# A change to a kernel

A Trainium2 kernel in Tile for eight cores. Each change is traced through the code before it is run; then its result is given, and at the end why.

## The inputs

From the reference program:

~~~python
kernel_name = 'mk_adj_resnorm_d1_adj_256_233329'
_drawn_inputs = setup_float32
def setup_float32(seed: int = 0):
    np.random.seed(seed)
    _w = jnp.asarray
    def _rec_inputs():
        import jax
        import jax.numpy as jnp
        _gk = jax.random.key(0)
        x = -0.0005207 + 1.001 * jax.random.normal(jax.random.fold_in(_gk, 1), (8, 2048, 256), jnp.float32)
        _a = jax.random.bernoulli(jax.random.fold_in(_gk, 2), 0.0078125, (8, 2048, 2048))
        _a = jnp.logical_or(_a, jnp.swapaxes(_a, -1, -2))
        _a = jnp.logical_or(_a, jnp.eye(2048, dtype=bool))
        _af = _a.astype(jnp.float32)
        _af = _af * jax.random.uniform(jax.random.fold_in(_gk, 3), (8, 2048, 2048), jnp.float32, 0.05, 1)
        adj = _af
        return x, adj
    x, adj = _rec_inputs()
    def _L0_gnn_setup():
        import math
        import jax, jax.numpy as jnp
        import numpy as np
        HIDDEN = 256
        HEADS = 8
        HEAD_DIM = HIDDEN // HEADS
        key = jax.random.key(0)
        ks = jax.random.split(key, 8)
        b, n = (2, 4096)
        node_state = jax.random.normal(ks[0], (b, n, HIDDEN), dtype=jnp.float32)
        adjacency = jax.random.uniform(ks[1], (b, n, n), dtype=jnp.float32)
        s = 1.0 / math.sqrt(HIDDEN)
        Wq = jax.random.uniform(ks[2], (HIDDEN, HIDDEN), jnp.float32, -s, s)
        Wk = jax.random.uniform(ks[3], (HIDDEN, HIDDEN), jnp.float32, -s, s)
        Wv = jax.random.uniform(ks[4], (HIDDEN, HIDDEN), jnp.float32, -s, s)
        Wo = jax.random.uniform(ks[5], (HIDDEN, HIDDEN), jnp.float32, -s, s)
        bo = jax.random.uniform(ks[6], (HIDDEN,), jnp.float32, -s, s)
        return {'node_state': node_state, 'adjacency': adjacency, 'Wq': Wq, 'Wk': Wk, 'Wv': Wv, 'Wo': Wo, 'bo': bo}
    _L0_gnn_all = _L0_gnn_setup()
    _L0_gnn_in = {k: v for k, v in _L0_gnn_all.items() if k in ('Wq', 'Wk', 'Wv', 'Wo', 'bo', )}
    del _L0_gnn_all
    return {
        "x": x,
        "adj": adj,
        "L0_gnn_Wq": _L0_gnn_in["Wq"],
        "L0_gnn_Wk": _L0_gnn_in["Wk"],
        "L0_gnn_Wv": _L0_gnn_in["Wv"],
        "L0_gnn_Wo": _L0_gnn_in["Wo"],
        "L0_gnn_bo": _L0_gnn_in["bo"],
    }
def setup_float32(seed=0):
    import zlib
    import numpy as np
    out = dict(_drawn_inputs(seed))
    spreads = {}
    factors = {}
    for name, (base, spread) in spreads.items():
        noise = np.random.default_rng([zlib.crc32(name.encode()), seed]).standard_normal(out[name].shape)
        drawn = base * np.exp(spread * noise) if base else spread * noise
        out[name] = jnp.asarray(drawn.astype(out[name].dtype))
    for name, factor in factors.items():
        out[name] = (out[name] * factor).astype(out[name].dtype)
    return out
def setup_inputs():
    return {k: jnp.asarray(v).astype(jnp.bfloat16) for k, v in setup_float32(0).items()}
~~~

## The kernel

This version passes the check below.

~~~python
from contextlib import ExitStack
import concourse.tile as tile
from concourse import bass, mybir
from concourse.masks import make_identity
F32 = mybir.dt.float32
BF16 = mybir.dt.bfloat16
ACTF = mybir.ActivationFunctionType
ALU = mybir.AluOpType
ENG = mybir.EngineType
N = 2048
D = 256
QB = 512
NCH = N // QB
NKB = 16
REC_LO, REC_HI = 2.0 ** -90, 2.0 ** 40
ADJ_HI = 2.0 ** 60
SCALE = 32.0 ** -0.5
GROUPS = [(0, 3), (3, 3), (6, 2)]
LAG = 4
LAG0 = 6
V_ACT = ()
EARLY = 18
SKIPS = ((5, 20), (9, 24), (13, 28))
NG = 18
BLOCKS = [(0, 0, 4), (1, 0, 4), (2, 0, 4), (3, 0, 2), (3, 2, 1), (3, 3, 1)]
LAST = len(BLOCKS) - 1
def input_shard_spec():
    b = ("core_a", "core_b", "hbm")
    return {"x": (b, None, None), "adj": (b, None, None)}
def kernel(tc: tile.TileContext, ins: dict, outs: list) -> None:
    nc = tc.nc
    x, adj = ins["x"], ins["adj"]
    out = outs[0]
    with ExitStack() as es:
        const = es.enter_context(tc.sbuf_pool(name="const", bufs=1))
        ms = es.enter_context(ExitStack())
        adjp = ms.enter_context(tc.sbuf_pool(name="adjp", bufs=2))
        pp = ms.enter_context(tc.sbuf_pool(name="pp", bufs=10))
        small = ms.enter_context(tc.sbuf_pool(name="small", bufs=2))
        pools = {}
        ident = const.tile([128, 128], BF16, name="ident")
        make_identity(nc, ident[:])
        V1 = const.tile([128, NKB, 8, 33], BF16, name="V1")
        nc.gpsimd.memset(V1[:, :, :, 32:33], 1.0)
        onesrow = const.tile([128, QB], BF16, name="onesrow")
        nc.vector.memset(onesrow[:], 1.0)
        bomat = const.tile([128, D], BF16, name="bomat")
        nc.gpsimd.memset(bomat[:], 0.0)
        eps = const.tile([128, 1], F32, name="eps")
        nc.gpsimd.memset(eps[:], 1e-5)
        eps6 = const.tile([128, 1], F32, name="eps6")
        nc.gpsimd.memset(eps6[:], 1e-6)
        RECS = const.tile([128, 16, 8, 1], F32, name="RECS")
        amax = const.tile([128, NCH, 8], F32, name="amax")
        good = const.tile([128, NG], BF16, name="good")
        flag = const.tile([1, 2], mybir.dt.int32, name="flag")
        xn = const.tile([128, NCH, 4, D], BF16, name="xn")
        wn = {}
        adjn = {}
        def load_x(c, eng=None):
            (eng or nc.sync).dma_start(out=xn[:, c, :, :], in_=x[0, c * QB:(c + 1) * QB, :].rearrange("(p t) c -> p t c", t=4))
        def load_w(nm):
            wn[nm] = const.tile([128, 2, D], BF16, name="wn" + nm)
            nc.sync.dma_start(out=wn[nm][:], in_=ins["L0_gnn_" + nm].rearrange("(a p) c -> p a c", p=128))
        def load_adj(qc, cs=range(4)):
            src = adj[0, qc * QB:(qc + 1) * QB, :].rearrange("(p t) k -> p t k", t=4)
            for c in cs:
                adjn[qc, c] = adjp.tile([128, 4, QB], BF16, name="adjn%d" % c, tag="adjn%d" % c)
                nc.sync.dma_start(out=adjn[qc, c][:], in_=src[:, :, c * QB:(c + 1) * QB])
        load_x(0, nc.scalar)
        load_w("Wq")
        load_w("Wk")
        load_x(1)
        load_w("Wv")
        load_adj(0, [0])
        load_x(2)
        load_adj(0, [1])
        load_x(3)
        load_adj(0, [2, 3])
        load_w("Wo")
        nc.sync.dma_start(out=bomat[0:1, :], in_=ins["L0_gnn_bo"][None, :])
        load_adj(1)
        wT = {}
        xT = const.tile([128, 2, N], BF16, name="xT")
        QT = [const.tile([128, N], BF16, name="QT%d" % g) for g in range(2)]
        KT = [const.tile([128, N], BF16, name="KT%d" % g) for g in range(2)]
        QZ = const.tile([128, 2, N], BF16, name="QZ")
        nc.gpsimd.memset(QZ[:], 0.0)
        adjT = {}
        step = [0, False]
        def copy(eng, dst, src):
            if eng == "act":
                nc.scalar.copy(dst, src)
            else:
                nc.vector.tensor_copy(out=dst, in_=src)
        def mtile(shape, dt):
            if step[1]:
                return pools["acc"].tile(shape, dt, name="acc", tag="acc")
            return pools["misc"].tile(shape, dt, name="m", tag="m")
        def weight_T(nm, eng="dve", ps=None):
            wT[nm] = const.tile([128, 2, D], BF16, name="wT" + nm)
            ps = mtile([128, 2 * QB], BF16) if ps is None else ps
            for a in range(2):
                for c in range(2):
                    nc.tensor.transpose(ps[:, c * D + a * 128: c * D + (a + 1) * 128], wn[nm][:, a, c * 128:(c + 1) * 128], ident[:])
            copy(eng, wT[nm][:].rearrange("p c d -> p (c d)"), ps[:, 0:QB])
        def x_T(c, eng="dve", ps=None):
            ps = mtile([128, 2 * QB], BF16) if ps is None else ps
            for a in range(2):
                for t in range(4):
                    nc.tensor.transpose(ps[:, a * QB + t * 128:a * QB + (t + 1) * 128], xn[:, c, t, a * 128:(a + 1) * 128], ident[:])
            copy(eng, xT[:, :, c * QB:(c + 1) * QB], ps[:].rearrange("p (a q) -> p a q", a=2))
        def proj_T(dst, nm, g, c, eng="dve", ps=None):
            ps = mtile([128, QB], F32) if ps is None else ps
            for a in range(2):
                nc.tensor.matmul(ps[:], wT[nm][:, a, g * 128:(g + 1) * 128], xT[:, a, c * QB:(c + 1) * QB],
                                 start=a == 0, stop=a == 1)
            copy(eng, dst[g][:, c * QB:(c + 1) * QB], ps[:])
            if dst is QT and g == 1:
                for j in range(2):
                    o = 64 + 32 * j
                    nc.sync.dma_start(out=QZ[o:o + 32, j, c * QB:(c + 1) * QB], in_=QT[1][o:o + 32, c * QB:(c + 1) * QB])
        def proj_V(g, c, eng="dve"):
            h0, nh = GROUPS[g]
            M = 32 * nh
            ps = mtile([128, 4, M], F32)
            for t in range(4):
                for a in range(2):
                    nc.tensor.matmul(ps[:, t, :], xT[:, a, c * QB + t * 128: c * QB + (t + 1) * 128],
                                     wT["Wv"][:, a, h0 * 32:h0 * 32 + M], start=a == 0, stop=a == 1)
            a = (V1[:, c * 4:c * 4 + 4, h0:h0 + nh, 0:32], ps[:].rearrange("p t (h d) -> p t h d", h=nh))
            if eng == "act":
                later.setdefault((step[0] + 1, "act"), []).append((0, copy, (eng,) + a))
            else:
                copy(eng, *a)
        def adj_T(qc, kp):
            if kp == 0:
                adjT[qc] = adjp.tile([128, NKB, QB], BF16, name="adjT")
            ps = mtile([128, 2, QB], BF16)
            for i in range(2):
                kb = kp * 2 + i
                c, t = kb // 4, kb % 4
                for qt in range(4):
                    nc.tensor.transpose(ps[:, i, qt * 128:(qt + 1) * 128],
                                        adjn[qc, c][:, qt, t:QB:4], ident[:])
            nc.vector.tensor_scalar(out=adjT[qc][:, kp * 2:kp * 2 + 2, :], in0=ps[:], scalar1=1e-6, scalar2=None,
                                    op0=ALU.add, op1=ALU.max, accum_out=amax[:, qc, kp:kp + 1])
        def warm(n):
            ps = mtile([128, QB], F32)
            for _ in range(n):
                nc.tensor.matmul(ps[:], onesrow[:, 0:128], onesrow[:], start=True, stop=True)
        slots = []
        first = {}
        for b, (c, t0, nt) in enumerate(BLOCKS):
            R = 4 // nt
            for g in range(3):
                first[b, g] = len(slots)
                slots += [(b, g, kb) for kb in range(0, NKB, R)]
        NS = len(slots)
        stile, ptile = {}, {}
        accs = {}
        attn_sb = {}
        def scores(i):
            b, g, kb = slots[i]
            c, t0, nt = BLOCKS[b]
            R, W = 4 // nt, nt * 128
            h0, nh = GROUPS[g]
            q0 = c * QB + t0 * 128
            s = pools["s"].tile([128, nh, R, W], F32, name="s", tag="s")
            for r in range(R):
                if g == 2:
                    for j in range(nh):
                        nc.tensor.matmul(s[:, j, r, :], KT[1][:, (kb + r) * 128:(kb + r + 1) * 128],
                                         QZ[:, j, q0:q0 + W], start=True, stop=True)
                    continue
                for j in range(nh):
                    f, o = (h0 + j) // 4, 32 * ((h0 + j) % 4)
                    nc.tensor.matmul(s[:, j, r, :], KT[f][o:o + 32, (kb + r) * 128:(kb + r + 1) * 128],
                                     QT[f][o:o + 32, q0:q0 + W], start=True, stop=True, tile_position=(o, 0))
            stile[i] = s
        def exp(i):
            b, g, kb = slots[i]
            nt = BLOCKS[b][2]
            nh = GROUPS[g][1]
            st = stile.pop(i)
            if i == NS - 1:
                ptile[i] = [pp.tile([128, nh, 2, nt * 128], BF16, name="p", tag="p") for _ in range(2)]
                for n, p in enumerate(ptile[i]):
                    nc.scalar.activation(p[:], st[:, :, 2 * n:2 * n + 2, :], ACTF.Exp, scale=SCALE)
                return
            p = pp.tile([128, nh, 4 // nt, nt * 128], BF16, name="p", tag="p")
            nc.scalar.activation(p[:].rearrange("p h r w -> p (h r w)"), st[:].rearrange("p h r w -> p (h r w)"),
                                 ACTF.Exp, scale=SCALE)
            ptile[i] = [p]
        def mult(i):
            b, g, kb = slots[i]
            c, t0, nt = BLOCKS[b]
            R, W = 4 // nt, nt * 128
            nh = GROUPS[g][1]
            R //= len(ptile[i])
            for n, p in enumerate(ptile[i]):
                k0 = kb + n * R
                a = adjT[c][:, k0:k0 + R, t0 * 128:t0 * 128 + W].unsqueeze(1).to_broadcast([128, nh, R, W])
                nc.vector.tensor_tensor(out=p[:], in0=p[:], in1=a, op=ALU.mult)
        def pv(i):
            b, g, kb = slots[i]
            nt = BLOCKS[b][2]
            R = 4 // nt
            h0, nh = GROUPS[g]
            hs, nhs, a = group_heads(b, g)
            if kb == 0 and h0 == hs:
                accs[b, a] = pools["misc" if b == LAST and g == 2 else "acc"].tile(
                    [128, nt, nhs, 33], F32, name="acc", tag="m" if b == LAST and g == 2 else "acc")
            acc = accs[b, a]
            ps = ptile.pop(i)
            for r in range(R):
                p, rp = ps[r * len(ps) // R], r % (R // len(ps))
                for j in range(nh):
                    for qt in range(nt):
                        nc.tensor.matmul(acc[:, qt, h0 - hs + j, :], p[:, j, rp, qt * 128:(qt + 1) * 128], V1[:, kb + r, h0 + j, :],
                                         start=(kb + r == 0 and h0 == hs and j == 0 and qt == 0), stop=kb + r == NKB - 1,
                                         skip_group_check=True)
        def group_heads(b, g):
            if b == LAST:
                return GROUPS[2] + (2,) if g == 2 else (0, 6, 0)
            return (0, 8, 0) if BLOCKS[b][2] == 1 else GROUPS[g] + (g,)
        def group_rec(b, g):
            c, t0, nt = BLOCKS[b]
            h0, nh, a = group_heads(b, g)
            nc.vector.reciprocal(RECS[:, c * 4 + t0:c * 4 + t0 + nt, h0:h0 + nh, :], accs[b, a][:, :, :, 32:33])
        def group_out(b, g):
            c, t0, nt = BLOCKS[b]
            h0, nh, a = group_heads(b, g)
            acc = accs.pop((b, a))
            if h0 == 0:
                attn_sb[b] = small.tile([128, nt, 8, 32], BF16, name="attn", tag="attn")
            rec = RECS[:, c * 4 + t0:c * 4 + t0 + nt, h0:h0 + nh, :]
            nc.vector.tensor_tensor(out=attn_sb[b][:, :, h0:h0 + nh, :], in0=acc[:, :, :, 0:32],
                                    in1=rec.to_broadcast([128, nt, nh, 32]), op=ALU.mult)
        def check_adj():
            ok = small.tile([128, NCH * 8], F32, name="oka", tag="oka")
            nc.vector.tensor_scalar(out=ok[:], in0=amax[:].rearrange("p c k -> p (c k)"), scalar1=ADJ_HI, scalar2=None, op0=ALU.is_le)
            nc.vector.tensor_reduce(out=good[:, 17:18], in_=ok[:], axis=mybir.AxisListType.X, op=ALU.min)
        def check_recs(t0, t1):
            n = (t1 - t0) * 8
            r = RECS[:, t0:t1, :, :].rearrange("p t h o -> p (t h o)")
            ok = small.tile([128, n], F32, name="ok", tag="ok")
            nc.vector.tensor_scalar(out=ok[:], in0=r, scalar1=REC_HI, scalar2=None, op0=ALU.is_le)
            both = good[:, 0:16] if n == 16 else ok[:]
            nc.vector.scalar_tensor_tensor(out=both, in0=r, scalar=REC_LO, in1=ok[:], op0=ALU.is_ge, op1=ALU.mult)
            if n > 16:
                nc.vector.tensor_reduce(out=good[:, 16:17], in_=ok[:], axis=mybir.AxisListType.X, op=ALU.min)
        attnT, ysb, mvs, rstds = {}, {}, {}, {}
        def attn_T(b):
            nt = BLOCKS[b][2]
            ps = mtile([128, 2, nt * 128], BF16)
            for t in range(nt):
                for a in range(2):
                    nc.tensor.transpose(ps[:, a, t * 128:(t + 1) * 128],
                                        attn_sb[b][:, t, a * 4:(a + 1) * 4, :].rearrange("p h d -> p (h d)"), ident[:])
            attnT[b] = small.tile([128, 2, nt * 128], BF16, name="attnT", tag="attnT")
            nc.vector.tensor_copy(out=attnT[b][:], in_=ps[:])
        def y_part(b, ts):
            c, t0, nt = BLOCKS[b]
            if b not in mvs:
                mvs[b] = small.tile([128, nt, 2], F32, name="mv", tag="mv")
                ysb[b] = small.tile([128, nt, D], F32, name="ysb", tag="ysb")
            ps = mtile([128, len(ts), D], F32)
            for n, t in enumerate(ts):
                nc.tensor.matmul(ps[:, n, :], ident[:], xn[:, c, t0 + t, :], start=True, stop=False)
                nc.tensor.matmul(ps[:, n, :], onesrow[:, 0:128], bomat[:], start=False, stop=False)
                for g in range(2):
                    nc.tensor.matmul(ps[:, n, :], attnT[b][:, g, t * 128:(t + 1) * 128], wT["Wo"][:, g, :],
                                     start=False, stop=g == 1)
            nc.vector.tensor_copy(out=ysb[b][:, ts[0]:ts[-1] + 1, :], in_=ps[:])
        sts = {}
        def ln_stats(b, t):
            sts[b, t] = small.tile([128, 6], F32, name="st", tag="st")
            nc.vector.bn_stats(out=sts[b, t][:], in_=ysb[b][:, t, :])
        def ln_aggr(b, t):
            nc.vector.bn_aggr(out=mvs[b][:, t, :], in_=sts.pop((b, t))[:])
        def ln_rstd(b):
            nt = BLOCKS[b][2]
            lnv = small.tile([128, nt], F32, name="lnv", tag="lnv")
            rstds[b] = small.tile([128, nt], F32, name="rstd", tag="rstd")
            nc.scalar.activation(lnv[:], mvs[b][:, :, 1], ACTF.Ln, bias=eps[:])
            nc.scalar.activation(rstds[b][:], lnv[:], ACTF.Exp, scale=-0.5)
        ress = {}
        def ln_apply(b, t):
            c, t0, nt = BLOCKS[b]
            if b not in ress:
                ress[b] = small.tile([128, nt * D + NG * (b == len(BLOCKS) - 1)], BF16, name="res", tag="res")
            res = ress[b]
            if b < len(BLOCKS) - 1:
                nc.vector.tensor_scalar(out=res[:, t * D:(t + 1) * D], in0=ysb[b][:, t, :], scalar1=mvs[b][:, t, 0:1],
                                        scalar2=rstds[b][:, t:t + 1], op0=ALU.subtract, op1=ALU.mult)
            else:
                yc = pp.tile([128, D], F32, name="yc", tag="p")
                nc.vector.tensor_scalar(out=yc[:], in0=ysb[b][:, t, :], scalar1=mvs[b][:, t, 0:1], scalar2=None, op0=ALU.subtract)
                nc.vector.tensor_scalar(out=res[:, 0:D], in0=yc[:], scalar1=rstds[b][:, t:t + 1], scalar2=None, op0=ALU.mult)
            if t < nt - 1:
                return
            last = b == len(BLOCKS) - 1
            W = nt * D + NG * last
            ev = adjp.tile([128, 8, W], BF16, name="every", tag="every")
            parts = [slice(0, 64), slice(64, 128)] if last else [slice(0, 128)]
            with tc.collective(replica_groups=[list(range(8))], shared_outs=[ev[:]], sems=len(parts)) as cc:
                for ps, recv in zip(parts, cc.sems):
                    cc.remote_dma_broadcast_einops(ev[ps], res[ps], remote_sem=recv, repeat="R p f -> S p R f")
                for ps, recv in zip(parts, cc.sems):
                    cc.wait_inc(recv, 16, acquire=[ev[ps]])
            for h, ps in enumerate(parts):
                dst = out[:, c * QB:(c + 1) * QB, :].rearrange("r (p t) c -> p r t c", t=4)[ps]
                eng = nc.scalar if h else nc.sync
                if nt == 1:
                    eng.dma_start(out=dst[:, :, t0, :], in_=ev[ps, :, 0:D])
                else:
                    for r in range(8):
                        eng.dma_start(out=dst[:, r, t0:t0 + nt, :], in_=ev[:, r, :].rearrange("p (t c) -> p t c", t=nt))
            if last:
                nc.vector.tensor_reduce(out=flag[0:1, 0:1], in_=ev[0:1, :, D:D + NG], axis=mybir.AxisListType.XY, op=ALU.min)
        tasks = []
        later = {}
        def task(due, ready, cost, fn, *a):
            tasks.append([due, ready, len(tasks), cost, fn, a])
        for c in range(1, 4):
            if c > 1:
                task(4 * c - 4, 0, 650, x_T, c)
                task(4 * c - 3, 0, 650, proj_T, KT, "Wk", 0, c)
        def vtask(due, cost, g, c, on_act):
            task(due, 0, 0 if on_act else cost, proj_V, g, c, "act" if on_act else "dve")
        for c in range(4):
            vtask(4 * c + LAG0 - 1, 600, 0, c, c in V_ACT)
        for kp in range(1, 8):
            task(2 * kp + sum(u <= 2 * kp + n for n, (u, v) in enumerate(SKIPS)), 0, 650, adj_T, 0, kp)
        f = first[0, 1]
        task(f - 5, 0, 650, proj_T, QT, "Wq", 1, 0)
        for c in range(4):
            task(f + 4 * c - (5 if c == 0 else 4), 0, 650, proj_T, KT, "Wk", 1, c)
            vtask(f + 4 * c + LAG - 2, 600, 1, c, False)
            vtask(first[0, 2] + 4 * c + LAG - 2, 450, 2, c, False)
        task(first[1, 0], 20, 480, weight_T, "Wo")
        for b in range(1, 4):
            c = BLOCKS[b][0]
            f = first[b, 0]
            for kp in range(8):
                R = 4 // BLOCKS[b][2]
                task(f + 2 * kp // R - 1, first[b - 1, 0] + LAG + 2, 610, adj_T, c, kp)
            for g in range(2):
                task(first[b, g] - 4, first[b - 1, 0] + LAG + 2, 610, proj_T, QT, "Wq", g, c)
        eng3 = {ENG.PE, ENG.Activation, ENG.DVE}
        with tc.manual_schedule(engines=eng3):
            nc.scalar.preload_act_table_set("natural_log_exp_and_others")
            with tc.psum_pool(name="pro", bufs=1) as pro:
                bank = {}
                for n in ("Wq", "xa", "xb", "Wk", "Qa", "Qb", "K", "K2"):
                    dt = F32 if n[0] in "QK" else BF16
                    bank[n] = pro.tile([128, QB if dt == F32 else 2 * QB], dt, name="pro_" + n)
                def fill(n):
                    for _ in range(n):
                        nc.tensor.matmul(bank["K2"][:], onesrow[:, 0:128], onesrow[:], start=True, stop=True)
                def proj_cols(dst, nm, n, c0, c1, eng):
                    ps = bank[n]
                    for a in range(2):
                        nc.tensor.matmul(ps[:, 0:c1 - c0], wT[nm][:, a, 0:128], xT[:, a, c0:c1], start=a == 0, stop=a == 1)
                    copy(eng, dst[0][:, c0:c1], ps[:, 0:c1 - c0])
                fill(4)
                weight_T("Wq", "act", bank["Wq"])
                for a in range(2):
                    for t in range(4):
                        nc.tensor.transpose(bank["x" + "ab"[a]][:, t * 128:(t + 1) * 128], xn[:, 0, t, a * 128:(a + 1) * 128], ident[:])
                    copy("dve", xT[:, a, 0:QB], bank["x" + "ab"[a]][:, 0:QB])
                weight_T("Wk", "act", bank["Wk"])
                proj_cols(QT, "Wq", "Qa", 0, 256, "dve")
                proj_cols(QT, "Wq", "Qb", 256, 512, "act")
                proj_cols(KT, "Wk", "K", 0, 128, "act")
                proj_cols(KT, "Wk", "K2", 128, 512, "dve")
                x_T(1, "dve", bank["Wk"])
            pools["s"] = ms.enter_context(tc.tile_pool(name="sps", bufs=2, space=bass.MemoryType.PSUM, reuse_waits="tile"))
            pools["acc"] = ms.enter_context(tc.tile_pool(name="acc", bufs=1, space=bass.MemoryType.PSUM, reuse_waits="tile"))
            pools["misc"] = ms.enter_context(tc.tile_pool(name="misc", bufs=1, space=bass.MemoryType.PSUM, reuse_waits="tile"))
            scores(0)
            adj_T(0, 0)
            step[1] = True
            weight_T("Wv")
            step[1] = False
            scores(1)
            proj_T(KT, "Wk", 0, 1)
            aT = None
            def tail_T(a):
                ps = pools["s"].tile([128, 128], BF16, name="s", tag="s")
                nc.tensor.transpose(ps[:], attn_sb[LAST][:, 0, a * 4:(a + 1) * 4, :].rearrange("p h d -> p (h d)"), ident[:])
                return ps
            npv = nm = 0
            lag = [{0: (LAG0,LAG0,LAG), 5: (LAG, 3, 2)}.get(b, (LAG,) * 3)[g] for b, g, kb in slots]
            credit = 0
            short = [any(g == 2 for b, g, kb in slots[i + 1:i + (3 if slots[i][1] == 1 else 2)]) for i in range(NS)] + [False] * (LAG + 2)
            avail = [0]
            for v in short:
                avail.append(avail[-1] + (not v))
            def work(i):
                nonlocal credit
                did = 0
                while True:
                    ready = sorted(t for t in tasks if t[1] <= i)
                    if not ready:
                        break
                    press = any(avail[max(t[0], i)] - avail[i] < m + 1 for m, t in enumerate(ready))
                    if not press and short[i]:
                        break
                    if did and ready[0][0] > i:
                        break
                    if not did and not press and credit < ready[0][3] and i >= EARLY or did == 2:
                        break
                    step[1] = did == 1 and i <= LAG0 - 2
                    t = ready[0]
                    tasks.remove(t)
                    t[4](*t[5])
                    credit -= t[3]
                    did += 1
                    step[1] = False
                    if t[4] in (attn_T, y_part):
                        b = t[5][0]
                        nt = BLOCKS[b][2]
                        h = 0
                        if t[4] is y_part:
                            ts = t[5][1]
                            h = ts[-1] + 1
                            for u in ts:
                                later.setdefault((i + 1 + u - ts[0], "pre"), []).append((335, ln_stats, (b, u)))
                                later.setdefault((i + 1 + u - ts[0], "dve"), []).append((75, ln_aggr, (b, u)))
                        if h < nt:
                            task(i + (12 if b < 2 else 1), i + (2 if b < 2 else 1), 300, y_part, b, list(range(nt))[h:h + 1])
                        else:
                            q = i + (4 if b < 4 else 3)
                            later.setdefault((q, "act"), []).append((0, ln_rstd, (b,)))
                            for u in range(nt):
                                later.setdefault((q + (b < 4) + u, "dve"), []).append((340, ln_apply, (b, u)))
                return did
            later[first[4, 0], "dve"] = [(200, check_adj, ())]
            later[first[LAST, 0] - 3, "dve"] = [(400, check_recs, (0, 14))]
            for i in range(NS + LAG + 2):
                step[0] = i
                if i < NS:
                    exp(i)
                    credit = min(max(credit, -800) + (462 if GROUPS[slots[i][1]][1] == 3 else 150), 1000)
                for cost, fn, a in later.pop((i, "act"), []):
                    fn(*a)
                if i + 2 < NS:
                    scores(i + 2)
                for cost, fn, a in later.pop((i, "pre"), []):
                    fn(*a)
                    credit -= cost
                if i < EARLY:
                    did = work(i)
                    if i < LAG0 and did < 2:
                        step[1] = True
                        warm(1)
                        step[1] = False
                n = i + 1 - len([v for v in SKIPS if v[0] <= i < v[1]])
                while nm < min(n, NS):
                    mult(nm)
                    nm += 1
                for cost, fn, a in later.pop((i, "dve"), []):
                    fn(*a)
                    credit -= cost
                if i >= EARLY:
                    did = work(i)
                n = 0
                while npv < NS and n < 2 + (npv >= first[4, 0]):
                    k = npv
                    b, g, kb = slots[k]
                    nt = BLOCKS[b][2]
                    if i < k + lag[k] or nm <= k or kb == 0 and not (nt == 1 and g) and (accs or n == 0 and k > 0 and i == k + lag[k] and i < NS):
                        break
                    pv(k)
                    npv += 1
                    n += 1
                    c, t0, nt = BLOCKS[b]
                    if kb == NKB - 4 // nt and sum(group_heads(b, g)[:2]) == sum(GROUPS[g]):
                        e = i + 1
                        later.setdefault((e, "dve" if b == LAST else "pre"), []).append((40 * nt, group_rec, (b, g)))
                        later.setdefault((e, "dve"), []).append((125 * nt, group_out, (b, g)))
                        if g == 2 and b < len(BLOCKS) - 1:
                            task(e + (12 if b < 2 else 1), e + (2 if b < 2 else 1), 150 * nt, attn_T, b)
                        break
                if i == NS + 1:
                    aT = [pp.tile([128, 128], BF16, name="aT", tag="p") for a in range(2)]
                    ps0 = tail_T(0)
                    y = pools["acc"].tile([128, 1, D], F32, name="acc", tag="acc")
                    nc.tensor.matmul(y[:, 0, :], ident[:], xn[:, BLOCKS[LAST][0], BLOCKS[LAST][1], :], start=True, stop=False)
                    nc.tensor.matmul(y[:, 0, :], onesrow[:, 0:128], bomat[:], start=False, stop=False)
                for qc, f in ((2, first[1, 0] - 2), (3, first[2, 0] - 2)):
                    if i == f:
                        load_adj(qc)
                if not did and i < NS and not short[i] and i < NS - 2:
                    warm(2)
            assert not tasks and not later, (tasks, later)
            b = len(BLOCKS) - 1
            ps1 = tail_T(1)
            nc.vector.tensor_copy(out=aT[0][:], in_=ps0[:])
            nc.tensor.matmul(y[:, 0, :], aT[0][:], wT["Wo"][:, 0, :], start=False, stop=False)
            nc.vector.tensor_copy(out=aT[1][:], in_=ps1[:])
            check_recs(14, 16)
            nc.tensor.matmul(y[:, 0, :], aT[1][:], wT["Wo"][:, 1, :], start=False, stop=True)
            ysb[b] = y
            mvs[b] = small.tile([128, 1, 2], F32, name="mv", tag="mv")
            cnt = pools["misc"].tile([128, NG], F32, name="m", tag="m")
            nc.tensor.matmul(cnt[:], onesrow[:, 0:128], good[:], start=True, stop=True)
            ln_stats(b, 0)
            ress[b] = small.tile([128, D + NG], BF16, name="res", tag="res")
            nc.vector.tensor_copy(out=ress[b][:, D:D + NG], in_=cnt[:])
            ln_aggr(b, 0)
            ln_rstd(b)
            ln_apply(b, 0)
        safe = nc.values_load(flag[0:1, 0:1], min_val=0, max_val=128)
        ms.close()
        with tc.If(safe < 128):
            true_max(tc, nc, const, adj, out, dict(QT=QT, KT=KT, V1=V1, wTo=wT["Wo"], xn=xn, ident=ident,
                                                   onesrow=onesrow, bomat=bomat, eps=eps, eps6=eps6))
def true_max(tc, nc, const, adj, out, T):
    QT, KT, V1, xn, ident = T["QT"], T["KT"], T["V1"], T["xn"], T["ident"]
    with ExitStack() as es:
        big = es.enter_context(tc.sbuf_pool(name="tm_big", bufs=1))
        sb = es.enter_context(tc.sbuf_pool(name="tm_sb", bufs=2))
        ps_s = es.enter_context(tc.psum_pool(name="tm_s", bufs=1))
        ps_t = es.enter_context(tc.psum_pool(name="tm_t", bufs=2))
        ps_a = es.enter_context(tc.psum_pool(name="tm_a", bufs=1))
        fin = big.tile([128, NCH, 4 * D], BF16, name="fin")
        fin_t = fin[:].rearrange("p c (t d) -> p (c t) d", t=4)
        xn_t = xn[:].rearrange("p c t d -> p (c t) d")
        adj_c = adj[0].rearrange("(c p t) k -> c t p k", c=NCH, t=4)
        dram = es.enter_context(tc.tile_pool(name="tm_dram", bufs=1, space=bass.MemoryType.DRAM))
        qd = dram.tile([D, N], BF16, name="qd")
        kd = dram.tile([D, N], BF16, name="kd")
        for f in range(2):
            nc.sync.dma_start(out=qd[f * 128:(f + 1) * 128, :], in_=QT[f][:])
            nc.sync.dma_start(out=kd[f * 128:(f + 1) * 128, :], in_=KT[f][:])
        with tc.For_i(0, NKB) as i:
            adj_i = adj_c[bass.ds(i // 4, 1), bass.ds(i % 4, 1), :, :].rearrange("c t p k -> p (c t k)")
            an = sb.tile([128, N], BF16, name="an")
            nc.sync.dma_start(out=an[:], in_=adj_i)
            la = sb.tile([128, N], F32, name="la")
            nc.scalar.activation(la[:].rearrange("p (c t q) -> p c t q", c=4, t=4),
                                 an[:].rearrange("p (c q t) -> p c t q", c=4, t=4), ACTF.Ln, bias=T["eps6"][:])
            at = sb.tile([128, 8, 32], BF16, name="at")
            with tc.For_i(0, 8) as h:
                qh = sb.tile([32, 128], BF16, name="qh")
                kh = sb.tile([32, N], BF16, name="kh")
                vh = sb.tile([128, NKB, 33], BF16, name="vh")
                nc.sync.dma_start(out=qh[:], in_=qd[bass.ds(h * 32, 32), bass.ds(i * 128, 128)])
                nc.sync.dma_start(out=kh[:], in_=kd[bass.ds(h * 32, 32), :])
                nc.vector.tensor_copy(out=vh[:], in_=V1[:, :, bass.ds(h, 1), :].rearrange("p k o d -> p k (o d)"))
                s = ps_s.tile([128, N], F32, name="s")
                for n in range(4):
                    nc.tensor.matmul(s[:, n * QB:(n + 1) * QB], qh[:], kh[:, n * QB:(n + 1) * QB],
                                     start=True, stop=True, tile_position=(0, 0))
                z = sb.tile([128, N], F32, name="z")
                nc.vector.scalar_tensor_tensor(out=z[:], in0=s[:], scalar=SCALE, in1=la[:], op0=ALU.mult, op1=ALU.add)
                mx = sb.tile([128, 2], F32, name="mx")
                nc.vector.tensor_reduce(out=mx[:, 0:1], in_=z[:], axis=mybir.AxisListType.X, op=ALU.max)
                nc.vector.tensor_scalar(out=mx[:, 1:2], in0=mx[:, 0:1], scalar1=-1.0, scalar2=None, op0=ALU.mult)
                p = sb.tile([128, N], BF16, name="p")
                nc.scalar.activation(p[:], z[:], ACTF.Exp, bias=mx[:, 1:2])
                pT = sb.tile([128, NKB, 128], BF16, name="pT")
                for half in range(2):
                    tp = ps_t.tile([128, 8, 128], BF16, name="tp")
                    for k in range(8):
                        kb = half * 8 + k
                        nc.tensor.transpose(tp[:, k, :], p[:, kb * 128:(kb + 1) * 128], ident[:])
                    nc.vector.tensor_copy(out=pT[:, half * 8:half * 8 + 8, :], in_=tp[:])
                acc = ps_a.tile([128, 33], F32, name="acc")
                for kb in range(NKB):
                    nc.tensor.matmul(acc[:], pT[:, kb, :], vh[:, kb, :], start=kb == 0, stop=kb == NKB - 1)
                rec = sb.tile([128, 1], F32, name="rec")
                nc.vector.reciprocal(rec[:], acc[:, 32:33])
                nc.vector.tensor_scalar(out=at[:, bass.ds(h, 1), :].rearrange("p o d -> p (o d)"), in0=acc[:, 0:32], scalar1=rec[:], scalar2=None, op0=ALU.mult)
            tp = ps_t.tile([128, 2, 128], BF16, name="tp")
            aT = sb.tile([128, 2, 128], BF16, name="aT")
            for a in range(2):
                nc.tensor.transpose(tp[:, a, :], at[:, a * 4:(a + 1) * 4, :].rearrange("p h d -> p (h d)"), ident[:])
            nc.vector.tensor_copy(out=aT[:], in_=tp[:])
            xr = sb.tile([128, D], BF16, name="xr")
            nc.vector.tensor_copy(out=xr[:], in_=xn_t[:, bass.ds(i, 1), :].rearrange("p o c -> p (o c)"))
            y = ps_a.tile([128, D], F32, name="y")
            for g in range(2):
                nc.tensor.matmul(y[:], aT[:, g, :], T["wTo"][:, g, :], start=g == 0, stop=False)
            nc.tensor.matmul(y[:], ident[:], xr[:], start=False, stop=False)
            nc.tensor.matmul(y[:], T["onesrow"][:, 0:128], T["bomat"][:], start=False, stop=True)
            st = sb.tile([128, 6], F32, name="st")
            mv = sb.tile([128, 2], F32, name="mv")
            nc.vector.bn_stats(out=st[:], in_=y[:])
            nc.vector.bn_aggr(out=mv[:], in_=st[:])
            rs = sb.tile([128, 2], F32, name="rs")
            nc.scalar.activation(rs[:, 0:1], mv[:, 1:2], ACTF.Ln, bias=T["eps"][:])
            nc.scalar.activation(rs[:, 1:2], rs[:, 0:1], ACTF.Exp, scale=-0.5)
            nc.vector.tensor_scalar(out=fin_t[:, bass.ds(i, 1), :].rearrange("p o c -> p (o c)"), in0=y[:],
                                    scalar1=mv[:, 0:1], scalar2=rs[:, 1:2], op0=ALU.subtract, op1=ALU.mult)
        for c in range(NCH):
            ev = big.tile([128, 8, 4 * D], BF16, name="tm_ev%d" % c)
            with tc.collective(replica_groups=[list(range(8))], shared_outs=[ev[:]], sems=1) as cc:
                (recv,) = cc.sems
                cc.remote_dma_broadcast_einops(ev[:], fin[:, c, :], remote_sem=recv, repeat="R p f -> S p R f")
                cc.wait_inc(recv, 16, acquire=[ev[:]])
            for r in range(8):
                nc.sync.dma_start(out=out[r, c * QB:(c + 1) * QB, :].rearrange("(p t) c -> p t c", t=4),
                                  in_=ev[:, r, :].rearrange("p (t c) -> p t c", t=4))
~~~

## The check

Each version is built for the chip and then run in the instruction-level simulator with its race detector on. The run must end, and the outputs must be finite and agree with the reference within bounds. A version can fail by a data race, a semaphore race, a deadlock, NaN or inf, wrong values, a read of memory that it has not written, or a refusal by the build. The simulator fills memory that was never written with NaN and refuses most reads of bytes that still belong to an earlier tile. Tile gives a tile its slot at its first write; tiles of one tag take their slots in the order in which the code first writes them, while other ready work may be reordered; a deadlock over slots is found when the kernel is built. The race detector takes semaphore waits and drains, with what follows from them, as order. Queue order serves between TensorE's matmuls and transposes, except in the row-tile case below; on another engine it does not order a compute instruction's write after an earlier compute instruction's read, whatever the distance. It also counts as data races, when nothing orders them, two engines on one PSUM bank and 32-partition quadrant, reads included; two matmuls from different row tiles of one tiling mode into one bank and quadrant; and two Pool instructions in which different Q7 cores both read or both write the same 16 partitions, the cores being counted from each operand's start partition. A wait on an engine's compute instruction covers its earlier compute instructions. Most reads of SBUF or PSUM bytes last written under another tensor's name are refused, padding included.

## Change 1, to the kernel above

~~~diff
--- before.py
+++ after.py
@@ -17,10 +17,10 @@
 SCALE = 32.0 ** -0.5
 GROUPS = [(0, 3), (3, 3), (6, 2)]
 LAG = 4
-LAG0 = 6
-V_ACT = ()
-EARLY = 18
-SKIPS = ((5, 20), (9, 24), (13, 28))
+LAG0 = 4
+V_ACT = (1, 2)
+EARLY = 6
+SKIPS = ()
 NG = 18
 BLOCKS = [(0, 0, 4), (1, 0, 4), (2, 0, 4), (3, 0, 2), (3, 2, 1), (3, 3, 1)]
 LAST = len(BLOCKS) - 1
@@ -332,11 +332,12 @@
         for c in range(4):
             vtask(4 * c + LAG0 - 1, 600, 0, c, c in V_ACT)
         for kp in range(1, 8):
-            task(2 * kp + sum(u <= 2 * kp + n for n, (u, v) in enumerate(SKIPS)), 0, 650, adj_T, 0, kp)
+            m = 2 * kp + sum(u <= 2 * kp + n for n, (u, v) in enumerate(SKIPS))
+            task(m - (m >= EARLY), 0, 650, adj_T, 0, kp)
         f = first[0, 1]
-        task(f - 5, 0, 650, proj_T, QT, "Wq", 1, 0)
+        task(f - 4, 0, 650, proj_T, QT, "Wq", 1, 0)
         for c in range(4):
-            task(f + 4 * c - (5 if c == 0 else 4), 0, 650, proj_T, KT, "Wk", 1, c)
+            task(f + 4 * c - (4 if c == 0 else 4), 0, 650, proj_T, KT, "Wk", 1, c)
             vtask(f + 4 * c + LAG - 2, 600, 1, c, False)
             vtask(first[0, 2] + 4 * c + LAG - 2, 450, 2, c, False)
         task(first[1, 0], 20, 480, weight_T, "Wo")
~~~

### Trace

1. The diff, hunk by hunk.
   - Constants: `LAG0` 6→4 (pv delay in block 0, V due dates, which early work uses tag "acc"), `V_ACT` ()→(1, 2) (two V copies move from Vector to Scalar), `EARLY` 18→6 (when `work` precedes `mult`), `SKIPS` emptied (mult no longer held back).
   - adj_T tasks: the due slot becomes m, or m-1 when m >= 6. This touches `adjT[0]`.
   - `proj_T(QT, g=1)` and the first `proj_T(KT, g=1)`: due at f-4 instead of f-5. These touch QT[1], KT[1] and QZ.

2. Due dates, with first[0,1]=16 and first[0,2]=32. x_T(2) 4, K c2 5, x_T(3) 8, K c3 9. V group 0: 3, 7, 11, 15. adj_T kp 1..7 has m = 2, 4, 6, 8, 10, 12, 14, so due 2, 4, 5, 7, 9, 11, 13. Q1 12; K1: 12, 16, 20, 24. V group 1: 18, 22, 26, 30. V group 2: 34, 38, 42, 46. The lag is 4 in all three groups of block 0.

3. Does `work` meet these dates? For i < 6 one task always runs, because the credit test needs `i >= EARLY`. A second runs only if its due is <= i.
   - i=0 adj kp1; i=1 V c0; i=2 x_T(2); i=3 kp2; i=4 K c2; i=5 kp3.
   - i=6: V c1 and kp4 are both due 7, so `1 < 2` makes press true and V c1 runs. The next due 7 > 6 stops the loop.
   - i=7 kp4; i=8 x_T(3); i=9 K c3, then kp5 as the second (due 9).
   - i=10: V c2 and kp6 are due 11, press holds, V c2 runs; i=11 kp6; i=12 Q1 and K1 c0, both due 12; i=13 kp7.
   - i=14: nothing is forced and credit is negative; i=15: V c3, with avail difference 0 < 1.
   - Then K1 c1 at 16, V1 c0 at 18, K1 c2 at 20.

4. Is `adjT` read before it is written? With SKIPS empty, n = i+1, so `mult(i)` is traced at i and slot i needs pair i//2. kp0 is written before the loop. kp1 (i=0) precedes mult(2), kp2 (i=3) precedes mult(4), kp3 (i=5) precedes mult(6).
   From i=6 on, `work` follows `mult`, so kp must be traced at least one trip earlier: kp4 at 7 for mult(8), kp5 at 9 for mult(10), kp6 at 11 for mult(12), kp7 at 13 for mult(14). The -1 in the due date covers exactly this, so the suspicion closes.

5. Are keys and queries ready for `scores(i + 2)`, which is traced before `work` in the same trip? Slot 8 is scored at i=6, K c2 came at 4. Slot 12 is scored at i=10, K c3 came at 9. Slot 16 is scored at i=14 and needs QT[1], KT[1] for heads 4 and 5: both come at 12. Slot 20 at i=18 has K1 c1 from 16; slot 24 at i=22 has K1 c2 from 20; slot 28 at i=26 has K1 c3 from 24 at the latest. QZ is first read for slot 32, at i=30, after its DMAs were traced at 12. Each x_T precedes the projections that read its columns: x_T(2) at 2, x_T(3) at 8.

6. Is V1 ready for pv? `if i < k + lag[k]` lets pv(0) go at i=4; V c0 came at 1. pv(4) goes at i=8. V c1 runs at i=6 with eng "act", so its copy is put in `later[(7, "act")]` and traced at i=7. pv(8) goes at i=12; V c2 runs at 10 and its copy is traced at 11. pv(12) at 16 has V c3 from 15.
   Group 1: pv(16) cannot go at 20, since `n == 0 and k > 0 and i == k + lag[k]` breaks, so it goes at 21; V1 c0 came at 18. V1 c1 is due 22 for pv(20), at 24 or later. Group 2 dates stay two slots before the reads.

7. Can the deferred Scalar copy tangle tag "m", which has one buffer? A second mtile in trip 6 or 10 would be first written before the copy of the earlier tile is traced. Step 3 shows that `work` does one task in each of those trips, and `not did` being false keeps `warm(2)` out. The next "m" writers are kp4 at i=7 and kp6 at i=11, traced after the "act" entries of their trips.
   On Scalar, exp(7) precedes the copy and waits on scores(7), issued at i=5, before the V matmuls. No cycle forms.

8. Is that copy legal? It reads PSUM fp32 [128, 4, 96], 1536 bytes of one 2 KiB bank, and writes bf16 into SBUF. By the Trainium skill's PSUM page ScalarE may read PSUM, and the narrow-write rule concerns PSUM outputs only. Column 32, the ones, is left alone. Tile derives the waits from PE to Scalar and from Scalar to the pv matmuls.

9. Tag "acc", one buffer. `step[1]` applies to second tasks only for i <= 2, and the `i < LAG0` warm runs through i=3. All those tiles are written and done before pv(0) opens the accumulator at i=4. After pv(15) at 19, group_out at 20 pops `accs`, and pv(16) opens a new tile at 21. At 21 pv catches up, with two in that trip. PSUM remains 6+1+1 banks.

10. Later slots. `short` holds for 30 to 46. At i=20 eleven tasks are due by 47 against ten non-short slots, so press runs one a trip; the eleventh, kp0 of block 1 (due 47), still sees 0 < 1 at i=30 and runs. QT for block 1 is earlier in order and is needed at i=46. Wo is due 48, when slots are free again. The task list drains, so the assert holds. With pv closer to exp and mult closer still, fewer than ten "p" tiles live at once.

11. Weighing: every moved write is traced before its first read, and no slot cycle appears. The riskiest new access is pv(4) reading V1 from the deferred Scalar copy; it is closed by `later.setdefault((step[0] + 1, "act"), ...)` with V c1 run at trip 6. The forecast is a pass.

Verdict before the run: it passes the check (chance of passing: 93 in 100).

### Result

The version passed the check.

## Why change 1 passed

A near version read memory that it had not written, or went out of bounds:

~~~text
concourse.bass_interp.WorkerFailure: Worker process crashed during simulation: 1 (exit code 1), 2 (exit code 1), 3 (exit code 1), 4 (exit code 1), 5 (exit code 1), 6 (exit code 1), 7 (exit code 1), 8 (exit code 1)
Worker 1 raised RuntimeError: Attempt to read data for sbuf tensor adjT_237 (id: 37) accessed memory that's uninitialized
(The other workers' errors are in this exception's `raised`, and on stderr.)
~~~

From that version to this one:

~~~diff
--- before.py
+++ after.py
@@ -333,5 +333,6 @@
             vtask(4 * c + LAG0 - 1, 600, 0, c, c in V_ACT)
         for kp in range(1, 8):
-            task(2 * kp + sum(u <= 2 * kp + n for n, (u, v) in enumerate(SKIPS)), 0, 650, adj_T, 0, kp)
+            m = 2 * kp + sum(u <= 2 * kp + n for n, (u, v) in enumerate(SKIPS))
+            task(m - (m >= EARLY), 0, 650, adj_T, 0, kp)
         f = first[0, 1]
         task(f - 4, 0, 650, proj_T, QT, "Wq", 1, 0)
~~~

The easiest place to break is `adjT[0]`. In the first sixteen slots `mult(i)` reads block i, half of the pair that `adj_T(0, i//2)` writes. With `EARLY = 6`, from trip 6 the code runs `mult` before `work`, so each pair must be traced a trip before the even slot that reads it. `task(m - (m >= EARLY), 0, 650, adj_T, 0, kp)` does this: kp4 to kp7 are due 7, 9, 11, 13 and run at exactly those trips, ahead of `mult(8)`, `mult(10)`, `mult(12)`, `mult(14)`.

The near version keeps due 8 for kp4. Recounted, its trips 5, 6 and 7 take kp3, V c1 and `x_T(3)`. After `x_T(3)`, `if did and ready[0][0] > i` stops trip 7, because kp4's date is 8. Trip 8 traces `mult(8)` first and only then kp4, so block 8 of `adjT` is read unwritten; block 9 is read by `mult(9)` at trip 9, after kp4. The message names tensor `adjT_237` and uninitialized memory; it gives no instruction, but only `mult` reads `adjT`, and by this recount `mult(8)` is the first to read it unwritten. The deciding rule, from the code and the message: a read traced before its only write gets no dependency on it and meets unwritten bytes.

In the kernel before the change, `EARLY = 18` put `work` before `mult` throughout these trips.

On a chip. No chip run of this version is shown, and a pass in the simulator leaves that open.

The trace in hindsight. Step 4 decided it: from trip 6 `work` follows `mult`, and the reduced due date covers that. Recounted: the trip table of step 3 holds, with credit -338 at trip 14; step 10's eleven tasks against ten non-short slots holds too. Step 11 ranks the deferred V copy first, yet the near version failed on `adjT`, the buffer step 4 had already closed. The pass settles for the simulator the open doubts about tag "m", V1 and the "p" tiles.

To carry over. When a change moves the trip at which a task loop switches from running before its consumer to after it, recompute each due date at the switch and check that every producer is traced a trip ahead of its first read.
